# Transformer block with causal rotary attention and a routed spline feed-forward layer

A Trainium2 kernel in raw Bass, and a series of changes to it. Each change is traced through the code, then its result is given.

The kernel runs eight batches of 512 tokens through layer norm, a fused projection, rotary causal attention, a residual, a router that chooses a cluster and a tile, spline lookups and a last norm. Each engine has its own program: the Tensor engine writes the PSUM buffers `psS`, `psO`, `psA` and `psC`, the Scalar engine does exponentials, other activation functions and some PSUM copies, the Vector and GpSimd engines do the other elementwise work and the reductions, and the sync engine loads the inputs and stores the output. Inside the batch loop, 20 steps per batch interleave attention of one batch with preparation of later batches and the router of earlier batches. `last_ones` finishes the final batches, and the output is stored in the five `CHUNKS`. Only counting semaphores order the engines, so each wait assumes that a given count stands for one given batch or chunk.

## The inputs

The reference program's inputs, by name, type and shape:

~~~text
L0_attn_x: float32 [8, 512, 128]
L0_attn_w_qkv: float32 [384, 128]
L0_attn_w_proj: float32 [128, 128]
L0_attn_q_norm_w: float32 [8]
L0_attn_k_norm_w: float32 [8]
L0_ffn_signatures_raw: float32 [64, 128]
L0_ffn_knot_values: float32 [8]
L0_ffn_temperature: float32 [1]
L0_ffn_compress_w1: float32 [128, 32]
L0_ffn_compress_b1: float32 [32]
L0_ffn_compress_w2: float32 [32, 2]
L0_ffn_compress_b2: float32 [2]
L0_ffn_spline_w1: float32 [64, 2, 16]
L0_ffn_spline_b1: float32 [64, 16]
L0_ffn_spline_w2: float32 [64, 16, 1]
L0_ffn_spline_b2: float32 [64, 1]
L0_ffn_directions: float32 [64, 128]
L0_ffn_norm_gamma: float32 [128]
L0_ffn_norm_beta: float32 [128]
L0_ffn_output_scale: float32 [1]
~~~

## The kernel

This version passes the check below. Parts that the changes do not touch are left out, as marked.

~~~python
from contextlib import ExitStack
import numpy as np
import concourse.bass as bass
from concourse import mybir
F32 = mybir.dt.float32
BF16 = mybir.dt.bfloat16
ALU = mybir.AluOpType
ACT = mybir.ActivationFunctionType
AX = mybir.AxisListType
P = 128
B, T, D = 8, 512, 128
H, HD = 16, 8
TT = T // P
NT = B * TT
NQ = H // 4
NP = 3
ROWS = 6 * HD
SROWS = ROWS + NP
Q_PARTS = (0, 0, 0, 1, 1, 2)
K_PARTS = (0, 1, 2, 0, 1, 0)
SLOTS = 5
SW = 1024
VW = 32
NTILE, TPC, NCL = 64, 8, 8
GRID, COMP, KNOTS = 16, 32, 8
NSC = NCL + NTILE + COMP
NG = TT * NCL
LINKS = 23
TABW = 4 * GRID + 1 + D
EPS_LN, EPS_RMS = 1e-5, 1e-6
SCALE = HD ** -0.5
THETA = 32.0
BIG = 3.0e38
MASKED = -1.0e30
SAFE = 70.0
GROUPS = ((0, 4), (4, 6), (6, 7), (7, 8))
CHUNKS = ((0, 2), (2, 4), (4, 6), (6, 7), (7, 8))
C_ID = 0
C_MASK = C_ID + P
C_COS = C_MASK + P
C_SIN = C_COS + TT * HD
C_STEP = C_SIN + TT * HD
C_J = C_STEP + KNOTS
C_PREF = C_J + KNOTS
C_EPS = C_PREF + 8
NCONST = C_EPS + 2
V_QW = 0
V_KW = V_QW + HD
V_KNOT = V_KW + HD
V_TEMP = V_KNOT + KNOTS
# ... lines 51 to 53 left out
V_GAM = V_B2 + 2
V_BET = V_GAM + D
V_OS = V_BET + D
NVEC = V_OS + 1
# ... lines 58 to 64 left out
def build(nc, x_d, wqkv_d, wproj_d, sig_d, cw1_d, tab_d, vec_d, const_d, out_d):
    with ExitStack() as ctx:
        def sb(name, shape, dt=F32):
            return ctx.enter_context(nc.sbuf_tensor(name, shape, dt))
        def psum(name, shape):
            return ctx.enter_context(nc.psum_tensor(name, shape, F32))
        def sem(name):
            return ctx.enter_context(nc.semaphore(name))
# ... lines 73 to 142 left out
        scratch = nc.dram_tensor("stacks", [B, 2, H, 6, HD, T], BF16, kind="Internal").ap()
# ... lines 144 to 198 left out
        def tiles_of(batches):
            return slice(batches[0] * TT, batches[1] * TT)
        def place(b):
            return b if isinstance(b, int) else 2
        def later(i, n):
            return i >= n if isinstance(i, int) else True
        @block.sync
        def _(sp):
            sp.dma_start(const[:, :], const_d).then_inc(const_in, 16)
            sp.dma_start(xs[:, 0], x_d[0].rearrange("(t p) d -> p t d", p=P)).then_inc(x0_in, 16)
            sp.dma_start(vec[:, :], vec_d.broadcast_to([P, NVEC])).then_inc(w_in, 16)
            sp.dma_start(wqkv[:, :], wqkv_d).then_inc(w_in, 16)
            sp.dma_start(xs[:, 1], x_d[1].rearrange("(t p) d -> p t d", p=P)).then_inc(x1_in, 16)
            sp.dma_start(sig[:, :], sig_d).then_inc(w_in, 16)
            sp.dma_start(wproj[:, :], wproj_d).then_inc(w_in, 16)
            sp.dma_start(wsc[:, NCL + NTILE:NSC], cw1_d).then_inc(w_in, 16)
            sp.dma_start(tab[0:NTILE, :], tab_d).then_inc(w_in, 16)
            sp.dma_start(tab[NTILE:P, :], tab_d).then_inc(w_in, 16)
            for i in range(2, B):
                sp.dma_start(xs[:, i], x_d[i].rearrange("(t p) d -> p t d", p=P)).then_inc(xr_in, 16)
            def store_parts(i):
                for qk, rows in enumerate((Q_PARTS, K_PARTS)):
                    sp.wait_ge(parts_done, i * 2 + (qk + 1))
                    for r in range(6):
                        sp.dma_start(scratch[i, qk, :, r], parts[:, qk, rows[r], :]).then_inc(scr_done, 16)
            def load_stack(i, j):
                if later(i, 1):
# ... lines 226 to 240 left out
            def body(b):
                k = place(b)
                if k < B - 1:
                    load_stacks(b + 1)
                if k < B - 2:
                    store_parts(b + 2)
            over_batches(sp, body)
            for k, (lo, hi) in enumerate(CHUNKS):
                if k < 3:
                    sp.wait_ge(out_ready, k + 1)
                else:
                    sp.wait_ge(last_ready, k - 2)
                for i in range(lo, hi):
                    sp.dma_start(out_d[i].rearrange("(t p) d -> p t d", p=P), xs[:, i]).then_inc(out_done, 16)
            sp.wait_ge(out_done, B * 16)
        @block.tensor
        def _(pe):
            def transposes(dst, srcs):
                for t, s in enumerate(srcs):
                    ins = nc.tensor.transpose(dst[:, t * P:(t + 1) * P], s, ident)
                return ins
            def norm_transposed(i):
                pe.wait_ge(xn_ready, i + 1)
                if later(i, 2):
                    pe.wait_ge(rest_done, 2 * i)
                elif i == 1:
                    pe.wait_ge(z_copied, TT)
                transposes(psA, [xn[:, t, :] for t in range(TT)]).then_inc(t1_done, 1)
            def project(i, t):
                if t == 0:
                    pe.wait_ge(xnT_done, i + 1)
                else:
                    pe.wait_ge(z_copied, i * TT + t)
                nc.tensor.matmul(psA[:, 0:3 * D], xnT[:, t * P:(t + 1) * P], wqkv[:, :],
                                 start=True, stop=True).then_inc(z_done, 1)
            def qk_transposed(i, qk):
                if qk == 0:
                    pe.wait_ge(qkr_done, i + 1)
                    pe.wait_ge(z_copied, (i + 1 if later(i, 1) else 2) * TT)
                    if later(i, 4):
                        pe.wait_ge(got_copied, 2 * i - 6)
                    if isinstance(i, int) and i == 1:
                        pe.wait_ge(rest_done, 2)
                else:
                    pe.wait_ge(rest_done, 2 * i + 1)
                transposes(psA, [qkr[:, t, qk, :] for t in range(TT)]).then_inc(kt_done, 1)
            def maxima(b, j):
                n = b * NQ + j
                pe.wait_ge(stack_in[j], (b + 1) * 64)
                if later(n, 1):
                    pe.wait_ge(exp_done, n * SLOTS - 1)
                for e in range(4 * TT):
                    c, qb = e // TT, e % TT
                    hh, gg = c // 2, c % 2
                    if later(n, 1) or e >= 2:
                        pe.wait_ge(smax_read, n * (4 * TT) + (e - 1))
                    bank = psS[:, j % 2, (e % 2) * 512:(e % 2) * 512 + 512]
                    nc.tensor.matmul(bank[:, 0:(qb + 1) * P],
                                     stq[64 * hh:64 * hh + ROWS, j, gg, qb * P:(qb + 1) * P],
                                     stk[64 * hh:64 * hh + ROWS, j, gg, 0:(qb + 1) * P], start=True, stop=False)
                    nc.tensor.matmul(bank[:, qb * P:(qb + 1) * P], mask_b[:, :], ident_b[:, :],
                                     start=False, stop=True).then_inc(smax_ready, 1)
                pe.wait_ge(nmax_ready, n + 1)
                for qb in range(TT):
                    ins = nc.tensor.transpose(psS[0:4 * NP, j % 2, qb * P:(qb + 1) * P],
                                              nparts[:, qb * 4:(qb + 1) * 4, :].rearrange("p c r -> p (c r)"), ident)
                ins.then_inc(shift_ps, 1)
                pe.wait_ge(shift_in, (n + 1) * 64)
# ... lines 309 to 327 left out
            def attend(b, j, kb):
# ... lines 329 to 336 left out
                for c in range(4):
                    u, off = unit_of(kb, c)
                    ins = nc.tensor.matmul(psO[32 * c:32 * c + VW, j % 2, kb * P:T],
                                           vaug[:, kb, 4 * j + c, :],
                                           pt[:, j % 2, u * SW + off:u * SW + off + T - kb * P],
                                           start=(kb == 0), stop=(kb == TT - 1))
                if kb == TT - 1:
                    ins.then_inc(pv_done, 1)
            def quad_transposed(b, j, free, value):
                n = b * NQ + j
                pe.wait_ge(o_copied, n + 1)
                if free is not None:
                    pe.wait_ge(free, value)
                transposes(psC, [oT[:, j % 2, t * P:(t + 1) * P] for t in range(TT)]).then_inc(ot_done, 1)
            def heads_transposed(i):
                pe.wait_ge(on_done, (i + 1) * NQ)
                transposes(psC, [on[:, t, :] for t in range(TT)]).then_inc(op_done, 1)
            def output_projection(i):
                pe.wait_ge(onT_done, i + 1)
                for t in range(TT):
                    ins = nc.tensor.matmul(psC[:, t * D:(t + 1) * D], turned[:, t * P:(t + 1) * P], wproj[:, :],
                                           start=True, stop=True)
                ins.then_inc(pr_done, 1)
            def router_transposed(i, free, value):
                pe.wait_ge(xf1_ready, i + 1)
                pe.wait_ge(free, value)
                transposes(psC, [xf1[:, t, :] for t in range(TT)]).then_inc(xt_done, 1)
            def router_scores(i):
                pe.wait_ge(xfT_done, i + 1)
# ... lines 366 to 369 left out
            def hot_transposed(i):
                pe.wait_ge(hot_ready, i + 1)
                if isinstance(i, int) and i >= B - 4:
                    pe.wait_ge(rest_done, 2 * B)
                else:
                    pe.wait_ge(z_copied, (i + 5) * TT)
                if later(i, 1):
                    pe.wait_ge(got_copied, 2 * i)
                transposes(psA, [hot[:, 2 * u:2 * u + 2, :].rearrange("p t n -> p (t n)") for u in range(2)])\
                    .then_inc(hot_done, 1)
            def gather(i, a, bank=psA):
                if a == 0:
                    pe.wait_ge(hotT_ready, i + 1)
                elif bank is psA:
                    pe.wait_ge(got_copied, 2 * i + 1)
                else:
                    pe.wait_ge(sc_copied, B)
                half = slice(NTILE * a, NTILE * (a + 1))
                for u in range(2):
                    ins = nc.tensor.matmul(bank[:, u * 256:u * 256 + TABW], hotT[half, u * P:(u + 1) * P], tab[half, :],
                                           start=True, stop=True)
                ins.then_inc(got_done, 1)
            def body(b, exact):
                k = place(b)
                for s in range(NQ * SLOTS):
                    j = s // SLOTS
                    bb, jj = (b, j + 1) if j < NQ - 1 else (b + 1, 0)
                    if j < NQ - 1 or k < B - 1:
                        if exact and s % SLOTS == 0:
                            maxima(bb, jj)
                        scores(bb, jj, s % SLOTS)
# ... lines 401 to 416 left out
                    if k >= 1:
                        if s == 1:
                            quad_transposed(b - 1, 3, on_done, b * NQ - 1)
                        if s == 3:
                            heads_transposed(b - 1)
                        if s == 5:
                            output_projection(b - 1)
                        if s == 10:
                            router_transposed(b - 1, on_done, b * NQ + 1)
                        if s == 12:
                            router_scores(b - 1)
                    if s == 7:
                        quad_transposed(b, 0, x1_done if k >= 1 else None, b)
                    if s == 14:
                        if k >= 1:
                            quad_transposed(b, 1, sc_copied, b)
                        else:
                            quad_transposed(b, 1, on_done, 1)
                    if s == 17:
                        quad_transposed(b, 2, on_done, b * NQ + 2)
            def last_ones():
                i = B - 1
                quad_transposed(i, 3, on_done, B * NQ - 1)
                heads_transposed(i)
                output_projection(i)
                router_transposed(i, x1_done, B)
                router_scores(i)
                hot_transposed(i - 1)
                gather(i - 1, 0)
                gather(i - 1, 1)
                hot_transposed(i)
                gather(i, 0)
                gather(i, 1, psC)
            pe.wait_ge(const_in, 16)
            pe.wait_ge(w_in, 7 * 16)
            for i in range(2):
                norm_transposed(i)
                for t in range(TT):
                    project(i, t)
            for i in range(2):
                qk_transposed(i, 0)
                qk_transposed(i, 1)
            pe.wait_ge(masks_ready, 1)
            pe.wait_ge(wsc_ready, 1)
            pe.wait_ge(zeros_ready, 2)
            def main(exact):
                if exact:
                    maxima(0, 0)
                for s in range(SLOTS):
                    scores(0, 0, s)
                over_batches(pe, lambda b: body(b, exact))
# ... lines 468 to 470 left out
        def _(act):
            def exp_tables():
                nc.scalar.preload_act_table_set("natural_log_exp_and_others")
            exp_tables()
            def rsqrt_start(out, tmp, in_, scale, eps, log_sem, done_sem, i):
                nc.scalar.activation(tmp, in_, ACT.Ln, bias=eps, scale=scale).then_inc(log_sem, 1)
                act.wait_ge(log_sem, i + 1)
                nc.scalar.activation(out, tmp, ACT.Exp, scale=-0.5).then_inc(done_sem, 1)
            def norm1(i):
                act.wait_ge(mv1, i + 1)
                rsqrt_start(lnr[:, 1, :], lnr[:, 0, :], mv[:, :, 1], 1.0, eps_ln, ln1, r01, i)
            def norm2(i):
                act.wait_ge(mv2, i + 1)
                rsqrt_start(lnrb[:, 1, :], lnrb[:, 0, :], mvb[:, :, 1], 1.0, eps_ln, ln2, r02, i)
            def norm_heads(i):
                act.wait_ge(ss_done, 2 * i + 2)
                rsqrt_start(rr[:, 1, :], rr[:, 5, :], rr[:, 0, :], 1.0 / HD, eps_rms, lnq, rq0, i)
            def copy_projected(i, t):
                act.wait_ge(z_done, i * TT + (t + 1))
                if t == 0 and later(i, 1):
                    act.wait_ge(zn_done, i)
                    act.wait_ge(v_moved, i)
                nc.scalar.activation(zqk[:, t, :], psA[:, 0:2 * D], ACT.Copy)
                nc.scalar.activation(vtok[:, 0, t, :], psA[:, 2 * D:3 * D], ACT.Copy).then_inc(z_copied, 1)
            def exponentials(b, j, s):
                g = b * (NQ * SLOTS) + (j * SLOTS + s)
                act.wait_ge(s_ready, g + 1)
                if s == 0 and later(b * NQ + j, 2):
                    act.wait_ge(pv_done, b * NQ + (j - 1))
                nc.scalar.activation(pt[:, j % 2, s * SW:(s + 1) * SW], psS[:, (j * SLOTS + s) % 2, :],
                                     ACT.Exp).then_inc(exp_done, 1)
            def copy_heads(i):
                act.wait_ge(op_done, i + 1)
                nc.scalar.activation(turned[:, :], psC[:, :], ACT.Copy).then_inc(onT_done, 1)
            def copy_router(i):
                act.wait_ge(xt_done, i + 1)
                nc.scalar.activation(turned[:, :], psC[:, :], ACT.Copy).then_inc(xfT_done, 1)
            def gate_exp(i, r):
                if r == 0:
                    act.wait_ge(sc_copied, i + 1)
                    if later(i, 1):
                        act.wait_ge(u7_ready, 2 * i)
                    nc.scalar.activation(ex[:, :].rearrange("p (t c) -> p t c", c=NCL), sc[:, :, 0:NCL], ACT.Exp,
                                         scale=nrt[:, 0:1]).then_inc(ex_done, 1)
                else:
                    act.wait_ge(sel_ready, i + 1)
                    nc.scalar.activation(ex[:, :], sel[:, :], ACT.Exp, scale=nrt[:, 0:1]).then_inc(ex_done, 1)
            def copy_hot(i):
                act.wait_ge(hot_done, i + 1)
                nc.scalar.activation(hotT[:, :], psA[:, 0:2 * P], ACT.Copy).then_inc(hotT_ready, 1)
            def copy_got(i, a, bank=psA):
                act.wait_ge(got_done, 2 * i + (a + 1))
                src = bank[:, :].rearrange("p (t n) -> p t n", t=2)
                nc.scalar.activation(got[:, i, a:TT:2, :], src[:, :, 0:TABW], ACT.Copy).then_inc(got_copied, 1)
            def gelu(g):
                c = tiles_of(GROUPS[g])
                act.wait_ge(hid_ready, GROUPS[g][1])
                nc.scalar.activation(hidf[:, c, :], hidf[:, c, :], ACT.Gelu).then_inc(gelu_done, 1)
            def tanh(g):
                c = tiles_of(GROUPS[g])
                act.wait_ge(comp_ready, g + 1)
                nc.scalar.activation(comp[:, :, c], comp[:, :, c], ACT.Tanh).then_inc(tanh_done, 1)
            def last_norm(k):
                c = tiles_of(CHUNKS[k])
                act.wait_ge(mv3, k + 1)
                rsqrt_start(lnrc[:, 1, c], lnrc[:, 0, c], mvc[:, c, 1], 1.0, eps_ln, ln3, r03, k)
# ... lines 537 to 543 left out
            def body(b, exact):
                k = place(b)
                for s in range(NQ * SLOTS):
# ... lines 547 to 582 left out
                    if (k, s) == (B - 1, 9):
                        last_norm(0)
                    if (k, s) == (B - 1, 14):
                        tanh(1)
                        gelu(2)
                        exp_tables()
            def last_ones():
                i = B - 1
                copy_heads(i)
                gate_exp(i - 1, 1)
                last_norm(1)
                norm2(i)
                copy_router(i)
                copy_hot(i - 1)
                gate_exp(i, 0)
                copy_got(i - 1, 0)
                copy_got(i - 1, 1)
                gelu(3)
                nc.scalar.preload_act_table_set("exp_and_others")
                tanh(2)
                gate_exp(i, 1)
                tanh(3)
                exp_tables()
                last_norm(2)
                copy_hot(i)
                copy_got(i, 0)
                copy_got(i, 1, psC)
                last_norm(3)
                last_norm(4)
            act.wait_ge(const_in, 16)
            norm1(0)
            for t in range(TT):
                copy_projected(0, t)
            norm1(1)
            norm_heads(0)
            for t in range(TT):
                copy_projected(1, t)
            norm_heads(1)
            norm1(2)
            def main(exact):
                if exact:
                    load_shift(0, 0)
                for s in range(SLOTS):
                    exponentials(0, 0, s)
                over_batches(act, lambda b: body(b, exact))
# ... lines 628 to 630 left out
        def _(dve):
            ncv = nc.vector
            def prepare():
# ... lines 634 to 650 left out
                link(ncv.tensor_scalar(sg[:, 0, 0:NCL], csum[:, 0], 0.0, None, ALU.is_lt))
                ncv.tensor_tensor(wsc[:, 0:NCL], csum[:, 1], sg[:, 0, 0:NCL], ALU.subtract).then_inc(wsc_ready, 1)
                link(ncv.tensor_scalar(nrt[:, 0:1], vec[:, V_TEMP:V_TEMP + 1], 1e-6, None, ALU.add))
                link(ncv.reciprocal(nrt[:, 1:2], nrt[:, 0:1]))
# ... lines 655 to 679 left out
            def carry():
                ncv.memset(gap[:, :], 0.0)
            def stats(src, st, m, stat_sem, mv_sem, i):
                for t in range(TT):
                    ins = ncv.bn_stats(st[:, t, :], src[:, t, :])
# ... lines 685 to 690 left out
            def refine(v_in, scale, eps, r, buf, nw, i):
# ... lines 692 to 697 left out
                return ncv.scalar_tensor_tensor(buf[:, 4, :], buf[:, 2, :], 1.5, r, ALU.add, ALU.mult)\
                    .then_inc(nw, 1)
            def norm1_stats(i):
                if isinstance(i, int) and i < 2:
                    dve.wait_ge((x0_in, x1_in)[i], 16)
                else:
                    dve.wait_ge(xr_in, 16 * (B - 2))
                stats(xs[:, i], st6, mv, stat1, mv1, i)
            def norm1(i):
                dve.wait_ge(r01, i + 1)
                refine(mv[:, :, 1], 1.0, EPS_LN, lnr[:, 1, :], lnr, nw1, i)
                dve.wait_ge(nw1, 3 * i + 3)
                if later(i, 1):
                    dve.wait_ge(t1_done, i)
                for t in range(TT):
                    ins = ncv.tensor_scalar(xn[:, t, :], xs[:, i, t, :], mv[:, t, 0:1], lnr[:, 4, t:t + 1],
                                            ALU.subtract, ALU.mult)
                ins.then_inc(xn_ready, 1)
            def copy_norm(i):
                dve.wait_ge(t1_done, i + 1)
                if later(i, 1):
                    dve.wait_ge(z_done, i * TT)
                ncv.tensor_copy(xnT[:, :], psA[:, :]).then_inc(xnT_done, 1)
            def head_sums(i, a):
                ts = slice(2 * a, 2 * a + 2)
                dve.wait_ge(z_copied, i * TT + (2 * a + 2))
                if later(i, 1):
                    dve.wait_ge(ss_done, 2 * i + (a - 1))
                ncv.tensor_tensor(sq[:, ts, :], zqk[:, ts, :], zqk[:, ts, :], ALU.mult).then_inc(sq_done, 1)
                dve.wait_ge(sq_done, 2 * i + (a + 1))
                if later(i, 1):
                    dve.wait_ge(nwq, 3 * i)
                n = 2 * 2 * H
                ncv.tensor_reduce(rr[:, 0, a * n:(a + 1) * n], sq[:, ts, :].rearrange("p t (g d) -> p (t g) d", d=HD),
                                  axis=AX.X, op=ALU.add).then_inc(ss_done, 1)
            def head_norm(i):
                dve.wait_ge(rq0, i + 1)
                if later(i, 1):
                    dve.wait_ge(zn_done, i)
                refine(rr[:, 0, :], 1.0 / HD, EPS_RMS, rr[:, 1, :], rr, nwq, i)
                dve.wait_ge(nwq, 3 * i + 3)
                if later(i, 1):
                    dve.wait_ge(rope_b, i)
                    dve.wait_ge(qkr_done, i)
                ncv.tensor_tensor(zn[:, :, :].rearrange("p t (g d) -> p (t g) d", d=HD),
                                  zqk[:, :, :].rearrange("p t (g d) -> p (t g) d", d=HD),
                                  rr[:, 4, :].unsqueeze(2).broadcast_to([P, TT * 2 * H, HD]), ALU.mult)\
                   .then_inc(zn_done, 1)
            def rotate_cos(i):
                dve.wait_ge(zn_done, i + 1)
                if later(i, 1):
                    dve.wait_ge(kt_done, 2 * i)
                ncv.tensor_tensor(q4, z4, cw.broadcast_to([P, 2 * TT, H, HD]), ALU.mult).then_inc(rope_a, 1)
            def rotate_sum(i):
                dve.wait_ge(rope_a, i + 1)
                dve.wait_ge(rope_b, i + 1)
                ncv.tensor_tensor(q4, q4, b4, ALU.add).then_inc(qkr_done, 1)
            def split(i, qk):
                dve.wait_ge(kt_done, 2 * i + (qk + 1))
                if qk == 0 and later(i, 1):
                    dve.wait_ge(scr_done, 12 * 16 * i)
                    dve.wait_ge(parts_done, 2 * i)
                ncv.tensor_copy(parts[:, qk, 0, :], psA[:, :]).then_inc(p1_done, 1)
                dve.wait_ge(p1_done, 2 * i + (qk + 1))
                ncv.tensor_tensor(rest[:, qk, :], psA[:, :], parts[:, qk, 0, :], ALU.subtract).then_inc(rest_done, 1)
                dve.wait_ge(rest_done, 2 * i + (qk + 1))
                ncv.tensor_copy(parts[:, qk, 1, :], rest[:, qk, :]).then_inc(p2_done, 1)
            def maxima(b, j):
                n = b * NQ + j
                for e in range(4 * TT):
                    c, qb = e // TT, e % TT
                    dve.wait_ge(smax_ready, n * (4 * TT) + (e + 1))
                    if e == 0 and later(n, 1):
                        dve.wait_ge(nmax_ready, n)
                    ncv.tensor_reduce(nmax[:, 0, qb * 4 + c:qb * 4 + c + 1],
                                      psS[:, j % 2, (e % 2) * 512:(e % 2) * 512 + (qb + 1) * P],
                                      axis=AX.X, op=ALU.max, negate=True).then_inc(smax_read, 1)
                dve.wait_ge(smax_read, (n + 1) * (4 * TT))
                if later(n, 1):
                    dve.wait_ge(shift_ps, n)
                for r in range(NP):
                    if r < NP - 1:
                        ncv.tensor_copy(nmax_b[:, r, :], nmax[:, r, :]).then_inc(nmax_step, 1)
                        dve.wait_ge(nmax_step, n * 4 + (2 * r + 1))
                        ncv.tensor_copy(nparts[:, :, r], nmax_b[:, r, :])
                        dst = nmax[:, 1, :] if r == 0 else nparts[:, :, 2]
                        ins = ncv.tensor_tensor(dst, nmax[:, r, :], nmax_b[:, r, :], ALU.subtract)
                        ins.then_inc(nmax_step, 1)
                        dve.wait_ge(nmax_step, n * 4 + (2 * r + 2))
                ncv.memset(gap[:, :], 0.0).then_inc(nmax_ready, 1)
                dve.wait_ge(shift_ps, n + 1)
                if later(n, 1):
                    dve.wait_ge(shift_in, n * 64)
                ncv.tensor_copy(shift[:, :], psS[0:4 * NP, j % 2, 0:512]).then_inc(shift_ready, 1)
            def copy_quad(b, j):
                n = b * NQ + j
                dve.wait_ge(pv_done, n + 1)
                if later(n, 2):
                    dve.wait_ge(ot_done, n - 1)
                ncv.tensor_copy(oT[:, j % 2, :], psO[:, j % 2, :]).then_inc(o_copied, 1)
            def normalise(b, j):
                n = b * NQ + j
# ... lines 800 to 808 left out
            def residual(i):
                dve.wait_ge(pr_done, i + 1)
                ncv.tensor_tensor(xs[:, i], psC[:, :].rearrange("p (t d) -> p t d", t=TT), xs[:, i], ALU.add)\
                   .then_inc(x1_done, 1)
            def norm2_stats(i):
                dve.wait_ge(x1_done, i + 1)
                carry()
                stats(xs[:, i], st6b, mvb, stat2, mv2, i)
            def norm2(i):
                dve.wait_ge(r02, i + 1)
                refine(mvb[:, :, 1], 1.0, EPS_LN, lnrb[:, 1, :], lnrb, nw2, i)
                dve.wait_ge(nw2, 3 * i + 3)
                if later(i, 1):
                    dve.wait_ge(xt_done, i)
                    dve.wait_ge(xf_stored, i)
                for t in range(TT):
                    ins = ncv.tensor_scalar(xf1[:, t, :], xs[:, i, t, :], mvb[:, t, 0:1], lnrb[:, 4, t:t + 1],
                                            ALU.subtract, ALU.mult)
                ins.then_inc(xf1_ready, 1)
            def copy_scores(i):
                dve.wait_ge(sc_done, i + 1)
                if later(i, 1):
                    dve.wait_ge(hid_ready, i)
                    dve.wait_ge(ex_done, 2 * i)
                ncv.tensor_copy(sc[:, :, :].rearrange("p t n -> p (t n)"), psC[:, 0:TT * NSC]).then_inc(sc_copied, 1)
            def link(ins, i, n):
                ins.then_inc(gate_step, 1)
                dve.wait_ge(gate_step, i * LINKS + n)
            def gates_start(i, r):
                n = r * 12
                dve.wait_ge(ex_done, 2 * i + (r + 1))
                link(ncv.tensor_scalar(ex[:, :], ex[:, :], 1.0, None, ALU.add), i, n + 1)
                link(ncv.reciprocal(gate[:, :], ex[:, :]), i, n + 2)
                ncv.tensor_scalar(u7[:, :], gate[:, :], float(KNOTS - 1), None, ALU.mult).then_inc(u7_ready, 1)
            def gates_finish(i, r, dst):
                n = r * 12
# ... lines 845 to 861 left out
                link(ncv.tensor_tensor(d3, p3, each, ALU.is_equal), i, n + 11)
            def choose_cluster(i):
                gates_finish(i, 0, hot_c)
                c3 = hot_c[:, :].rearrange("p (t c) -> p t c", c=NCL)
                s4 = step[:, :, :].rearrange("p (t a) c -> p t a c", t=TT)
                link(ncv.tensor_tensor(s4, sc[:, :, NCL:NCL + NTILE].rearrange("p t (c a) -> p t a c", c=NCL),
                                       c3.unsqueeze(2).broadcast_to([P, TT, TPC, NCL]), ALU.mult), i, 12)
                ncv.tensor_reduce(sel[:, :].rearrange("p (t a) -> p t a", a=TPC), s4, axis=AX.X, op=ALU.add)\
                   .then_inc(sel_ready, 1)
# ... lines 871 to 884 left out
            def compress(g):
                c = tiles_of(GROUPS[g])
                dve.wait_ge(prod_ready, 2 * g + 2)
                ncv.tensor_reduce(comp[:, 0, c], prod0[:, c, :], axis=AX.X, op=ALU.add)
                chain(ncv.tensor_reduce(comp[:, 1, c], prod1[:, c, :], axis=AX.X, op=ALU.add))
                shape = [P, 2, c.stop - c.start]
                ncv.tensor_tensor(comp[:, :, c], comp[:, :, c],
                                  vec[:, V_B2:V_B2 + 2].unsqueeze(2).broadcast_to(shape), ALU.add)\
                   .then_inc(comp_ready, 1)
            def splines(g):
# ... lines 895 to 911 left out
                chain(ncv.tensor_tensor(m, m, gotf[:, c, 4 * GRID], ALU.add))
                ncv.tensor_scalar(m, m, vec[:, V_OS:V_OS + 1], None, ALU.mult).then_inc(mag_ready, 1)
            def spline_out(k):
                c = tiles_of(CHUNKS[k])
# ... lines 916 to 919 left out
                ins.then_inc(y_ready, 1)
            def end_stats(k):
                c = tiles_of(CHUNKS[k])
                dve.wait_ge(y_ready, k + 1)
                for t in range(c.start, c.stop):
                    ins = ncv.bn_stats(st6c[:, t, :], xff[:, t, :])
                ins.then_inc(stat3, 1)
                dve.wait_ge(stat3, k + 1)
                for t in range(c.start, c.stop):
                    ins = ncv.bn_aggr(mvc[:, t, :], st6c[:, t, :])
                ins.then_inc(mv3, 1)
            def norm3(k):
                c = tiles_of(CHUNKS[k])
                dve.wait_ge(r03, k + 1)
                refine(mvc[:, c, 1], 1.0, EPS_LN, lnrc[:, 1, c], lnrc[:, :, c], nw3, k)
                dve.wait_ge(nw3, 3 * k + 3)
                for t in range(c.start, c.stop):
                    ins = ncv.tensor_scalar(xff[:, t, :], xff[:, t, :], mvc[:, t, 0:1], lnrc[:, 4, t:t + 1],
                                            ALU.subtract, ALU.mult)
                ins.then_inc(yn_ready, 1)
# ... lines 940 to 946 left out
            def finish(k):
# ... lines 948 to 950 left out
                dve.wait_ge(nw3, 3 * k + 3)
                dve.wait_ge(centred, k - 2)
                dve.wait_ge(beta_in, k + 1)
                for t in range(c.start, c.stop):
                    ins = ncv.scalar_tensor_tensor(xsf[:, t, :], xff[:, t, :], lnrc[:, 4, t:t + 1], xsf[:, t, :],
                                                   ALU.mult, ALU.add)
                ins.then_inc(last_ready, 1)
            def body(b, exact):
                k = place(b)
                for s in range(NQ * SLOTS):
                    j = s // SLOTS
                    bb, jj = (b, j + 1) if j < NQ - 1 else (b + 1, 0)
                    if exact and s % SLOTS == 0 and (j < NQ - 1 or k < B - 1):
                        maxima(bb, jj)
                    if s == 0:
# ... lines 966 to 996 left out
                    if s == 11 and k < B - 2:
                        head_norm(b + 2)
                        rotate_cos(b + 2)
                    if s == 13 and k >= 1:
                        copy_scores(b - 1)
                    if s == 15:
                        normalise(b, 1)
                        if k >= 1:
                            gates_start(b - 1, 0)
                        copy_quad(b, 2)
                        if k < B - 2:
                            rotate_sum(b + 2)
                    if s == 16 and 1 <= k < B - 1:
                        choose_cluster(b - 1)
                    if s == 18:
                        if k < B - 2:
                            split(b + 2, 0)
                        normalise(b, 2)
                    if s == 19 and k < B - 2:
                        split(b + 2, 1)
                    if (k, s) == (B - 2, 8):
                        compress(0)
                    if (k, s) == (B - 1, 0):
                        splines(0)
                    if (k, s) == (B - 1, 8):
                        end_stats(0)
                    if (k, s) == (B - 1, 10):
                        compress(1)
                    if (k, s) == (B - 1, 13):
                        norm3(0)
            def last_ones():
                i = B - 1
                copy_quad(i, 3)
                choose_cluster(i - 1)
                normalise(i, 3)
                gates_start(i - 1, 1)
                splines(1)
                end_stats(1)
                residual(i)
                norm2_stats(i)
                norm2(i)
                choose_tile(i - 1)
                copy_scores(i)
                gates_start(i, 0)
                norm3(1)
                choose_cluster(i)
                compress(2)
                gates_start(i, 1)
                end_stats(2)
                compress(3)
                choose_tile(i)
                norm3(2)
                splines(2)
                spline_out(3)
                end_stats(3)
                centre(3)
                splines(3)
                spline_out(4)
                end_stats(4)
                finish(3)
                centre(4)
                finish(4)
            norm1_stats(0)
            norm1(0)
            copy_norm(0)
            prepare()
            norm1_stats(1)
            head_sums(0, 0)
            head_sums(0, 1)
            norm1(1)
            copy_norm(1)
            head_norm(0)
            rotate_cos(0)
            rotate_sum(0)
            split(0, 0)
            head_sums(1, 0)
            split(0, 1)
            head_sums(1, 1)
            head_norm(1)
            rotate_cos(1)
            norm1_stats(2)
            rotate_sum(1)
            norm1(2)
            split(1, 0)
            split(1, 1)
            def main(exact):
                n[0] = 0
                if exact:
                    maxima(0, 0)
                over_batches(dve, lambda b: body(b, exact))
            either(dve, main)
            last_ones()
        @block.gpsimd
        def _(pool):
# ... lines 1091 to 1098 left out
            pool.wait_ge(zeros_ready, 2)
            def rotate_sin(i):
                pool.wait_ge(zn_done, i + 1)
                if later(i, 1):
                    pool.wait_ge(qkr_done, i)
                half = HD // 2
                for a, c in ((0, half), (half, 0)):
                    ins = ncg.tensor_tensor(b4[:, :, :, a:a + half], z4[:, :, :, c:c + half],
                                            sw[:, :, :, a:a + half].broadcast_to([P, 2 * TT, H, half]), ALU.mult)
                ins.then_inc(rope_b, 1)
            def split(i, qk):
                n = 2 * i + (qk + 1)
                pool.wait_ge(p2_done, n)
                ncg.tensor_tensor(parts[:, qk, 2, :], rest[:, qk, :], parts[:, qk, 1, :], ALU.subtract)\
                   .then_inc(parts_done, 1)
# ... lines 1114 to 1121 left out
            def move_values(i):
                pool.wait_ge(z_copied, (i + 1) * TT)
                if later(i, 1):
                    pool.wait_ge(v_ready, i * NQ)
                ncg.tensor_tensor(vtok[:, 1], vtok[:, 0], one.broadcast_to([P, TT, D]), ALU.mult).then_inc(v_moved, 1)
            def lines(i, r):
                n = 2 * (2 * i + r)
# ... lines 1129 to 1140 left out
            def hidden(i):
                pool.wait_ge(sc_copied, i + 1)
                ncg.tensor_tensor(hid[:, i], sc[:, :, NCL + NTILE:NSC],
                                  vec[:, V_B1:V_B1 + COMP].unsqueeze(1).broadcast_to([P, TT, COMP]), ALU.add)\
# ... lines 1145 to 1148 left out
            def products(g):
                c = tiles_of(GROUPS[g])
                pool.wait_ge(gelu_done, g + 1)
                if g == 0:
                    pool.wait_ge(kt_done, 2 * B)
                for a, prod in enumerate((prod0, prod1)):
                    w2 = vec[:, V_W2 + a * COMP:V_W2 + (a + 1) * COMP]
# ... lines 1156 to 1179 left out
            def residual_out(k):
                c = tiles_of(CHUNKS[k])
                pool.wait_ge(scaled, k + 1)
                pool.wait_ge(beta_in, k + 1)
                ncg.tensor_tensor(xsf[:, c, :], xsf[:, c, :], xff[:, c, :], ALU.add).then_inc(out_ready, 1)
            def body(b):
                k = place(b)
                if k >= 1:
                    values(b, 3)
                if k < B - 1:
                    move_values(b + 1)
                if k >= 2:
                    lines(b - 2, 1)
                if k == B - 2:
                    add_beta(0)
                    add_beta(1)
                if k == B - 1:
                    products(1)
                    spline_out(0, 0)
                if k < B - 1:
                    values(b + 1, 0)
                if k == B - 2:
                    products(0)
                if k >= 1:
                    store_xf(b - 1)
                if k == B - 1:
                    spline_out(1, 0)
                if k < B - 1:
                    values(b + 1, 1)
                if k < B - 2:
                    rotate_sin(b + 2)
                if k >= 1:
                    hidden(b - 1)
                if k < B - 1:
                    values(b + 1, 2)
                if k >= 1:
                    lines(b - 1, 0)
                if k == B - 1:
                    products(2)
                    scale(0)
                if k < B - 2:
                    split(b + 2, 0)
                    split(b + 2, 1)
            def last_ones():
                i = B - 1
                lines(i - 1, 1)
                add_beta(2)
                spline_out(2, 1)
                store_xf(i)
                hidden(i)
                lines(i, 0)
                products(3)
                add_beta(3)
                add_beta(4)
                lines(i, 1)
                residual_out(0)
                scale(1)
                residual_out(1)
                scale(2)
                residual_out(2)
            pool.wait_ge(rope_ready, 1)
            move_values(0)
            for j in range(NQ):
                values(0, j)
            for i in range(2):
                rotate_sin(i)
                split(i, 0)
                split(i, 1)
            over_batches(pool, body)
            last_ones()
def shape_constants():
    c = np.zeros((P, NCONST), np.float32)
    p = np.arange(P)
    c[:, C_ID:C_ID + P] = np.eye(P)
    c[:, C_MASK:C_MASK + P] = np.where(p[None, :] >= p[:, None], 0.0, MASKED)
    freqs = np.float32(THETA) ** (-np.arange(0, HD, 2, dtype=np.float32) / HD)
    ang = np.arange(T, dtype=np.float32)[:, None] * freqs[None, :]
    cos, sin = np.cos(ang).reshape(TT, P, HD // 2), np.sin(ang).reshape(TT, P, HD // 2)
    both = np.concatenate([cos, cos], -1).transpose(1, 0, 2)
# ... lines 1259 to 1267 left out
def kernel(**inputs):
# ... lines 1269 to 1289 left out
    args = [nc.dram_tensor(k, v.shape, mybir.dt.from_np(v.dtype), kind="ExternalInput").ap()
            for k, v in arrays.items()]
    out = nc.dram_tensor("out", (B, T, D), F32, kind="ExternalOutput").ap()
# ... lines 1293 to 1296 left out
~~~

## The check

Each version is built for the chip and then run in the instruction-level simulator with its race detector on. The run must end, and the outputs must be finite and agree with the reference within bounds. A version can fail by a data race (a PSUM bank conflict among them), a semaphore race, a deadlock, NaN or inf, wrong values, a read of memory that it has not written, or a refusal by the build. The simulator fills memory that was never written with NaN and refuses most reads of bytes that still belong to an earlier tile.

## Change 1, to the kernel above

This one passes the check and is taken as given; a later change starts from it.

~~~diff
--- before.py
+++ after.py
@@ -377,16 +377,14 @@
                     pe.wait_ge(got_copied, 2 * i)
                 transposes(psA, [hot[:, 2 * u:2 * u + 2, :].rearrange("p t n -> p (t n)") for u in range(2)])\
                     .then_inc(hot_done, 1)
-            def gather(i, a, bank=psA):
+            def gather(i, a):
                 if a == 0:
                     pe.wait_ge(hotT_ready, i + 1)
-                elif bank is psA:
+                else:
                     pe.wait_ge(got_copied, 2 * i + 1)
-                else:
-                    pe.wait_ge(sc_copied, B)
                 half = slice(NTILE * a, NTILE * (a + 1))
                 for u in range(2):
-                    ins = nc.tensor.matmul(bank[:, u * 256:u * 256 + TABW], hotT[half, u * P:(u + 1) * P], tab[half, :],
+                    ins = nc.tensor.matmul(psA[:, u * 256:u * 256 + TABW], hotT[half, u * P:(u + 1) * P], tab[half, :],
                                            start=True, stop=True)
                 ins.then_inc(got_done, 1)
             def body(b, exact):
@@ -446,7 +444,7 @@
                 gather(i - 1, 1)
                 hot_transposed(i)
                 gather(i, 0)
-                gather(i, 1, psC)
+                gather(i, 1)
             pe.wait_ge(const_in, 16)
             pe.wait_ge(w_in, 7 * 16)
             for i in range(2):
@@ -518,9 +516,9 @@
             def copy_hot(i):
                 act.wait_ge(hot_done, i + 1)
                 nc.scalar.activation(hotT[:, :], psA[:, 0:2 * P], ACT.Copy).then_inc(hotT_ready, 1)
-            def copy_got(i, a, bank=psA):
+            def copy_got(i, a):
                 act.wait_ge(got_done, 2 * i + (a + 1))
-                src = bank[:, :].rearrange("p (t n) -> p t n", t=2)
+                src = psA[:, :].rearrange("p (t n) -> p t n", t=2)
                 nc.scalar.activation(got[:, i, a:TT:2, :], src[:, :, 0:TABW], ACT.Copy).then_inc(got_copied, 1)
             def gelu(g):
                 c = tiles_of(GROUPS[g])
@@ -586,11 +584,12 @@
                         tanh(1)
                         gelu(2)
                         exp_tables()
+                    if (k, s) == (B - 1, 19):
+                        last_norm(1)
             def last_ones():
                 i = B - 1
+                gate_exp(i - 1, 1)
                 copy_heads(i)
-                gate_exp(i - 1, 1)
-                last_norm(1)
                 norm2(i)
                 copy_router(i)
                 copy_hot(i - 1)
@@ -605,9 +604,9 @@
                 exp_tables()
                 last_norm(2)
                 copy_hot(i)
+                last_norm(3)
                 copy_got(i, 0)
-                copy_got(i, 1, psC)
-                last_norm(3)
+                copy_got(i, 1)
                 last_norm(4)
             act.wait_ge(const_in, 16)
             norm1(0)
@@ -1006,7 +1005,7 @@
                         copy_quad(b, 2)
                         if k < B - 2:
                             rotate_sum(b + 2)
-                    if s == 16 and 1 <= k < B - 1:
+                    if s == 16 and k >= 1:
                         choose_cluster(b - 1)
                     if s == 18:
                         if k < B - 2:
@@ -1024,14 +1023,14 @@
                         compress(1)
                     if (k, s) == (B - 1, 13):
                         norm3(0)
+                    if (k, s) == (B - 1, 18):
+                        end_stats(1)
             def last_ones():
                 i = B - 1
                 copy_quad(i, 3)
-                choose_cluster(i - 1)
+                gates_start(i - 1, 1)
                 normalise(i, 3)
-                gates_start(i - 1, 1)
                 splines(1)
-                end_stats(1)
                 residual(i)
                 norm2_stats(i)
                 norm2(i)
~~~

## Change 2, to the kernel above

~~~diff
--- before.py
+++ after.py
@@ -202,6 +202,14 @@
             return b if isinstance(b, int) else 2
         def later(i, n):
             return i >= n if isinstance(i, int) else True
+        def norm_bank(i):
+            return psS[:, 0, 512 * i:512 * i + 512] if isinstance(i, int) and i < 2 else psA[:, :]
+        def projection_bank(i, t):
+            return (psA[:, :], psC[:, :], psO[:, 0], psO[:, 1])[t] if isinstance(i, int) and i < 2 else psA[:, :]
+        def heads_bank(i, qk):
+            if isinstance(i, int) and i == 0:
+                return psS[:, 1, 512 * qk:512 * qk + 512]
+            return psC[:, :] if isinstance(i, int) and i == 1 and qk == 1 else psA[:, :]
         @block.sync
         def _(sp):
             sp.dma_start(const[:, :], const_d).then_inc(const_in, 16)
@@ -263,27 +271,27 @@
                 pe.wait_ge(xn_ready, i + 1)
                 if later(i, 2):
                     pe.wait_ge(rest_done, 2 * i)
-                elif i == 1:
-                    pe.wait_ge(z_copied, TT)
-                transposes(psA, [xn[:, t, :] for t in range(TT)]).then_inc(t1_done, 1)
+                transposes(norm_bank(i), [xn[:, t, :] for t in range(TT)]).then_inc(t1_done, 1)
             def project(i, t):
                 if t == 0:
                     pe.wait_ge(xnT_done, i + 1)
-                else:
+                if isinstance(i, int) and i < 2:
+                    if i == 1:
+                        pe.wait_ge(z_copied, t + 1)
+                elif t > 0:
                     pe.wait_ge(z_copied, i * TT + t)
-                nc.tensor.matmul(psA[:, 0:3 * D], xnT[:, t * P:(t + 1) * P], wqkv[:, :],
+                nc.tensor.matmul(projection_bank(i, t)[:, 0:3 * D], xnT[:, t * P:(t + 1) * P], wqkv[:, :],
                                  start=True, stop=True).then_inc(z_done, 1)
             def qk_transposed(i, qk):
                 if qk == 0:
                     pe.wait_ge(qkr_done, i + 1)
-                    pe.wait_ge(z_copied, (i + 1 if later(i, 1) else 2) * TT)
+                    if later(i, 1):
+                        pe.wait_ge(z_copied, (i + 1) * TT)
                     if later(i, 4):
                         pe.wait_ge(got_copied, 2 * i - 6)
-                    if isinstance(i, int) and i == 1:
-                        pe.wait_ge(rest_done, 2)
-                else:
+                elif later(i, 2):
                     pe.wait_ge(rest_done, 2 * i + 1)
-                transposes(psA, [qkr[:, t, qk, :] for t in range(TT)]).then_inc(kt_done, 1)
+                transposes(heads_bank(i, qk), [qkr[:, t, qk, :] for t in range(TT)]).then_inc(kt_done, 1)
             def maxima(b, j):
                 n = b * NQ + j
                 pe.wait_ge(stack_in[j], (b + 1) * 64)
@@ -345,8 +353,7 @@
             def quad_transposed(b, j, free, value):
                 n = b * NQ + j
                 pe.wait_ge(o_copied, n + 1)
-                if free is not None:
-                    pe.wait_ge(free, value)
+                pe.wait_ge(free, value)
                 transposes(psC, [oT[:, j % 2, t * P:(t + 1) * P] for t in range(TT)]).then_inc(ot_done, 1)
             def heads_transposed(i):
                 pe.wait_ge(on_done, (i + 1) * NQ)
@@ -426,7 +433,7 @@
                         if s == 12:
                             router_scores(b - 1)
                     if s == 7:
-                        quad_transposed(b, 0, x1_done if k >= 1 else None, b)
+                        quad_transposed(b, 0, *((x1_done, b) if k >= 1 else (rest_done, 4)))
                     if s == 14:
                         if k >= 1:
                             quad_transposed(b, 1, sc_copied, b)
@@ -457,6 +464,7 @@
                 qk_transposed(i, 0)
                 qk_transposed(i, 1)
             pe.wait_ge(masks_ready, 1)
+            pe.wait_ge(rest_done, 2)
             pe.wait_ge(wsc_ready, 1)
             pe.wait_ge(zeros_ready, 2)
             def main(exact):
@@ -490,8 +498,9 @@
                 if t == 0 and later(i, 1):
                     act.wait_ge(zn_done, i)
                     act.wait_ge(v_moved, i)
-                nc.scalar.activation(zqk[:, t, :], psA[:, 0:2 * D], ACT.Copy)
-                nc.scalar.activation(vtok[:, 0, t, :], psA[:, 2 * D:3 * D], ACT.Copy).then_inc(z_copied, 1)
+                bank = projection_bank(i, t)
+                nc.scalar.activation(zqk[:, t, :], bank[:, 0:2 * D], ACT.Copy)
+                nc.scalar.activation(vtok[:, 0, t, :], bank[:, 2 * D:3 * D], ACT.Copy).then_inc(z_copied, 1)
             def exponentials(b, j, s):
                 g = b * (NQ * SLOTS) + (j * SLOTS + s)
                 act.wait_ge(s_ready, g + 1)
@@ -611,9 +620,9 @@
                 last_norm(4)
             act.wait_ge(const_in, 16)
             norm1(0)
+            norm1(1)
             for t in range(TT):
                 copy_projected(0, t)
-            norm1(1)
             norm_heads(0)
             for t in range(TT):
                 copy_projected(1, t)
@@ -717,7 +726,7 @@
                 dve.wait_ge(t1_done, i + 1)
                 if later(i, 1):
                     dve.wait_ge(z_done, i * TT)
-                ncv.tensor_copy(xnT[:, :], psA[:, :]).then_inc(xnT_done, 1)
+                ncv.tensor_copy(xnT[:, :], norm_bank(i)).then_inc(xnT_done, 1)
             def head_sums(i, a):
                 ts = slice(2 * a, 2 * a + 2)
                 dve.wait_ge(z_copied, i * TT + (2 * a + 2))
@@ -757,9 +766,10 @@
                 if qk == 0 and later(i, 1):
                     dve.wait_ge(scr_done, 12 * 16 * i)
                     dve.wait_ge(parts_done, 2 * i)
-                ncv.tensor_copy(parts[:, qk, 0, :], psA[:, :]).then_inc(p1_done, 1)
+                bank = heads_bank(i, qk)
+                ncv.tensor_copy(parts[:, qk, 0, :], bank).then_inc(p1_done, 1)
                 dve.wait_ge(p1_done, 2 * i + (qk + 1))
-                ncv.tensor_tensor(rest[:, qk, :], psA[:, :], parts[:, qk, 0, :], ALU.subtract).then_inc(rest_done, 1)
+                ncv.tensor_tensor(rest[:, qk, :], bank, parts[:, qk, 0, :], ALU.subtract).then_inc(rest_done, 1)
                 dve.wait_ge(rest_done, 2 * i + (qk + 1))
                 ncv.tensor_copy(parts[:, qk, 1, :], rest[:, qk, :]).then_inc(p2_done, 1)
             def maxima(b, j):
@@ -1059,11 +1069,11 @@
             norm1_stats(0)
             norm1(0)
             copy_norm(0)
+            norm1_stats(1)
             prepare()
-            norm1_stats(1)
+            norm1(1)
             head_sums(0, 0)
             head_sums(0, 1)
-            norm1(1)
             copy_norm(1)
             head_norm(0)
             rotate_cos(0)
~~~

The change spreads the first two batches' norm transposes, projections and head transposes over `psS`, `psA`, `psC` and `psO`, and adapts the waits and startup order. Two things are to be checked: whether each borrowed bank has been read before `scores`, `attend` or `quad_transposed` writes it, and whether the `norm1(1)` calls moved earlier leave `mv`, `lnr` and `xn` intact for batch 0's readers.

`norm_bank` puts batches 0 and 1 in `psS[:, 0]`; `copy_norm` reads them and raises `xnT_done`, and `project(1, 0)` waits for 2. `heads_bank(0, qk)` is `psS[:, 1]`, last read by the subtraction that raises `rest_done`, and `pe.wait_ge(rest_done, 2)` stands before `main`, so `scores` finds `psS` free. `project(1, 2)` and `project(1, 3)` use `psO`; `qk_transposed(1, 0)` waits for `z_copied` at 8, before any `attend`. `qk_transposed(1, 1)` uses `psC`, and `quad_transposed(0, 0)` now waits for `rest_done` at 4.

Vector runs `norm1_stats(1)` after `copy_norm(0)`, whose `t1_done` at 1 follows `xn_ready` at 1, raised by the last `tensor_scalar` of `norm1(0)`. Batch 0's reads of `mv` and `lnr` are over by then. Scalar's `norm1(1)` writes `lnr` only after `mv1` at 2, from `norm1_stats(1)`. Vector's `norm1(1)` writes `xn` after `t1_done` at 1, when batch 0's transposes have read it. Scalar's `norm1(1)` needs none of the `copy_projected(0, t)` calls behind it.

Verdict: it passes the check.

Result: the version passed the check.

## Change 3, on top of change 2

~~~diff
--- before.py
+++ after.py
@@ -1079,16 +1079,16 @@
             rotate_cos(0)
             rotate_sum(0)
             split(0, 0)
+            split(0, 1)
             head_sums(1, 0)
-            split(0, 1)
             head_sums(1, 1)
             head_norm(1)
             rotate_cos(1)
             norm1_stats(2)
             rotate_sum(1)
-            norm1(2)
             split(1, 0)
             split(1, 1)
+            norm1(2)
             def main(exact):
                 n[0] = 0
                 if exact:
@@ -1249,12 +1249,14 @@
                 residual_out(2)
             pool.wait_ge(rope_ready, 1)
             move_values(0)
+            rotate_sin(0)
+            split(0, 0)
+            split(0, 1)
             for j in range(NQ):
                 values(0, j)
-            for i in range(2):
-                rotate_sin(i)
-                split(i, 0)
-                split(i, 1)
+            rotate_sin(1)
+            split(1, 0)
+            split(1, 1)
             over_batches(pool, body)
             last_ones()
 def shape_constants():
~~~

The change reorders the startup: the Vector engine runs `split(0, 1)` before `head_sums(1, 0)` and `norm1(2)` after both `split(1, ...)` calls, and GpSimd runs batch 0's rotation and splits before `values(0, j)`. Two things are to be checked: whether `split(1, 0)` can get its `scr_done` and `parts_done` counts before `norm1(2)` runs, and whether no wait ahead of `values(0, j)` depends on `v_ready`.

Vector's `split(1, 0)` waits for `kt_done` at 3, `scr_done` at 192 and `parts_done` at 2. `parts_done` comes from the Pool's `split(0, 0)` and `split(0, 1)`, which need `p2_done` at 1 and 2 from Vector's splits of batch 0, printed earlier. `store_parts(0)` waits on those two counts and issues 12 transfers of 16, which make 192. `kt_done` at 3 needs `qkr_done` at 2 and `z_copied` at 8. `norm1(2)` raises only `nw1` and `xn_ready`, and none of these waits names either.

Ahead of `values(0, j)` the Pool runs `move_values(0)`, `rotate_sin(0)` and two splits. For `i = 0`, `later(i, 1)` is false, so `move_values(0)` skips `v_ready` and waits for `z_copied` at 4. `rotate_sin(0)` waits for `zn_done` at 1, from `head_norm(0)`. The splits wait for `p2_done`, which needs `kt_done` at 2, and PE issues `qk_transposed(0, 1)` before `main` and so before any `attend`. No `v_ready` enters.

Verdict: it passes the check.

Result: the version passed the check.

## Change 4, to the kernel above

~~~diff
--- before.py
+++ after.py
@@ -446,7 +446,7 @@
                 gather(i - 1, 1)
                 hot_transposed(i)
                 gather(i, 0)
-                gather(i, 1, psC)
+                gather(i, 1)
             pe.wait_ge(const_in, 16)
             pe.wait_ge(w_in, 7 * 16)
             for i in range(2):
~~~

The change makes the Tensor engine's last `gather(i, 1)` use the default bank `psA` and its wait on `got_copied`, in place of `psC` and `sc_copied`. Two things are to be checked: whether the last `copy_got` reads the bank that this `gather` writes, and whether the wait for `got_copied` at `2 * i + 1` keeps `psA` until `copy_got(i, 0)` has read it.

`copy_got(i, 1, psC)` on Scalar is unchanged: it waits for `got_done` at 16 and reads `psC`, columns 0 to 192 and 256 to 448, since `TABW` is 193. `gather(7, 1)` now writes those columns of `psA` and raises `got_done` to 16. The wait is met, but `psC` holds what `router_transposed(7)` and `router_scores(7)` left: scores in `TT * NSC` = 416 columns and transposed `xf1` above them. All of it is written memory, so nothing is refused. `got[:, i, a:TT:2, :]` with `a = 1`, tiles 1 and 3 of the last batch, receives this router data in place of table rows.

`got_copied` at 2 * 7 + 1 = 15 is raised by `copy_got(7, 0)`, which reads `psA`, so `gather(7, 1)` overwrites nothing unread. What it puts in `psA` has no reader.

`splines(3)` covers `GROUPS[3]`, which is batch 7, and reads `gotf`. Half of that batch's tokens are computed from router data, and the output leaves the bound.

Verdict: it gives wrong values.

Result: the version gave wrong values.

~~~text
output 0 (8, 512, 128): relative error 1.655e-01 (under 2e-2 is asked for); farthest at (7, 493, 25): 1.6969835758209229 for -7.605072021484375
~~~

## Change 5, to the kernel above

~~~diff
--- before.py
+++ after.py
@@ -605,9 +605,9 @@
                 exp_tables()
                 last_norm(2)
                 copy_hot(i)
+                last_norm(3)
                 copy_got(i, 0)
-                copy_got(i, 1, psC)
-                last_norm(3)
+                copy_got(i, 1)
                 last_norm(4)
             act.wait_ge(const_in, 16)
             norm1(0)
~~~

The change makes the Scalar engine's final `copy_got(i, 1)` read the default bank `psA` instead of `psC`, and moves `last_norm(3)` ahead of `copy_got(i, 0)`. Two things are to be checked: whether `last_norm(3)` can get `mv3` at 4 before the last batch's `got_copied` increments, and whether the last `gather(i, 1)` writes the bank that `copy_got(i, 1)` reads.

`last_norm(3)` waits for `mv3` at 4. `end_stats` runs in the order 0, 1, 2, 3, so the fourth increment is `end_stats(3)`, which Vector issues after `splines(2)` and `spline_out(3)` and before `splines(3)`. `CHUNKS[3]` and `GROUPS[2]` are both batch 6, whose `copy_got(i - 1, 0)` and `copy_got(i - 1, 1)` stand ahead on Scalar. `norm3(2)` needs `r03` at 3, from `last_norm(2)`, also ahead. The earlier place of `last_norm(3)` closes no circle with `got_copied` at 15 or 16.

PE still ends with `gather(i, 1, psC)`, which waits for `sc_copied` at 8, writes `psC` and raises `got_done` to 16. `copy_got(7, 1)` waits for 16 and now reads `psA`. The last writer of `psA` is `gather(7, 0)`, whose rows belong to tiles 0 and 2. Hence `got` for tiles 1 and 3 of batch 7 receives the table rows of tiles 0 and 2.

The memory is written and each read is ordered, so only the values show it: half of batch 7 uses another tile's spline data.

Verdict: it gives wrong values.

Result: the version gave wrong values.

~~~text
output 0 (8, 512, 128): relative error 8.583e-02 (under 2e-2 is asked for); farthest at (7, 141, 25): -2.1564793586730957 for -8.426149368286133
~~~

## Change 6, on top of change 1

~~~diff
--- before.py
+++ after.py
@@ -953,7 +953,7 @@
                 for t in range(c.start, c.stop):
                     ins = ncv.scalar_tensor_tensor(xsf[:, t, :], xff[:, t, :], lnrc[:, 4, t:t + 1], xsf[:, t, :],
                                                    ALU.mult, ALU.add)
-                ins.then_inc(last_ready, 1)
+                ins.then_inc(out_ready, 1)
             def body(b, exact):
                 k = place(b)
                 for s in range(NQ * SLOTS):
~~~

The change makes the last instruction of the Vector engine's `finish` increment `out_ready` instead of `last_ready`. Two things are to be checked: whether the sync engine's waits on `last_ready` for the last two `CHUNKS` can be met, and whether each `out_ready` count it waits for guarantees that `residual_out` has written the chunk of `xs` about to be stored.

For chunks 3 and 4 the sync engine runs `sp.wait_ge(last_ready, k - 2)`, for 1 and 2. The only printed increment of `last_ready` was the one in `finish`, called as `finish(3)` and `finish(4)`, and it now goes to `out_ready`. Those waits cannot be met, and sync parks there. That shows only when every engine has stopped.

Chunks 0 to 2 wait for `out_ready` at 1, 2 and 3. The Pool's three `residual_out` calls raise it, and Vector's `finish(3)` and `finish(4)` now add two more. `finish(3)` waits for `nw3` at 12, `centred` at 1 and `beta_in` at 4. The last is `add_beta(3)`, which the Pool issues before `residual_out(0)`. None of these counts names a `residual_out` or sync's first wait.

The wait for 1 can thus be met by `finish(3)` as well as by `residual_out(0)`, and sync may send `xs[:, 0]` before the Pool has added `xff`. Vector makes this increment while the engines still run, so the ambiguous count is met ahead of the parked waits.

Verdict: it fails with a semaphore race.

Result: the version failed with a semaphore race.

~~~text
SemaphoreRace: DVE (I-11267) increments semaphore 198:out_ready from 3 to 4 and is not ordered after SP (I-417)'s wait for it >= 1, which can be met by Pool (I-11633) (incremented it to 1) and also by this update: on hardware the wait may pass after either.
~~~
